# A change to a kernel

A Trainium2 kernel in raw Bass. Each change is traced through the code before it is run; then its result is given, and at the end why.

## The inputs

From the reference program:

~~~python
kernel_name = 'mk_hybrid_d1_jaxref_r8_4ddf9f'
~~~

The reference program's inputs, by name, type and shape:

~~~text
L0_attn_a_x: float32 [8, 512, 128]
L0_attn_a_Wq: float32 [128, 128]
L0_attn_a_Wk: float32 [128, 128]
L0_attn_a_Wv: float32 [128, 128]
L0_attn_a_Wo: float32 [128, 128]
L0_attn_b_Wq: float32 [6, 128, 128]
L0_attn_b_bq: float32 [6, 128]
L0_attn_b_Wk: float32 [6, 128, 128]
L0_attn_b_bk: float32 [6, 128]
L0_attn_b_Wv: float32 [6, 128, 128]
L0_attn_b_bv: float32 [6, 128]
L0_attn_b_Wo: float32 [6, 128, 128]
L0_attn_b_bo: float32 [6, 128]
L0_attn_b_ln1_w: float32 [6, 128]
L0_attn_b_ln1_b: float32 [6, 128]
L0_attn_b_W1: float32 [6, 128, 512]
L0_attn_b_b1: float32 [6, 512]
L0_attn_b_W2: float32 [6, 512, 128]
L0_attn_b_b2: float32 [6, 128]
L0_attn_b_ln2_w: float32 [6, 128]
L0_attn_b_ln2_b: float32 [6, 128]
L0_attn_b_lnf_w: float32 [128]
L0_attn_b_lnf_b: float32 [128]
L0_ffn_w_gate: float32 [352, 128]
L0_ffn_w_up: float32 [352, 128]
L0_ffn_w_down: float32 [128, 352]
~~~

## The kernel

This version passes the check below. Parts that the changes do not touch are left out, as marked.

~~~python
from contextlib import ExitStack
import concourse.bass as bass
import numpy as np
from concourse import mybir
P = 128
F32 = mybir.dt.float32
F32R = mybir.dt.float32r
BF16 = mybir.dt.bfloat16
I32 = mybir.dt.int32
ALU = mybir.AluOpType
ACT = mybir.ActivationFunctionType
AX_X = mybir.AxisListType.X
BATCH, SEQ, D = 8, 512, 128
NT = SEQ // P
LAYERS, HEADS, DFF, INNER = 6, 16, 512, 352
HD = D // HEADS
ITEMS = LAYERS * BATCH
NCH = DFF // P
EPS_LN, EPS_ATTN = 1e-5, 1e-6
QBLK = 16
CHUNKS = [(0, 128), (128, 128), (256, INNER - 256)]
IPAD = 384
XBLK, HBLK = D // QBLK, INNER // QBLK
# ... lines 24 to 75 left out
class Sem:
    def __init__(self, handle, per, ahead):
        self.h, self.per, self.ahead = handle, per, ahead
    def now(self, t, k=None):
        return (t + self.ahead) * self.per + (self.per if k is None else k)
    def prev(self, t):
        return (t + self.ahead) * self.per
# ... lines 83 to 97 left out
def of_batch(tile, b):
    if isinstance(b, int):
        return tile[:, b, :]
    return tile[:, bass.ds(b, 1), :].rearrange("p o n -> p (o n)")
# ... lines 102 to 105 left out
def over_block(scale, n):
    return scale.unsqueeze(2).broadcast_to([P, n, QBLK])
def layers_kernel(nc, x, wq, wk, wv, wo, bwqkvo, bw1, bw2, bbias, bcols, brows, wgate, wup, wdown,
                  consts, out):
    ctx = ExitStack()
    with ctx:
        def sb(name, shape, dt=F32):
            return ctx.enter_context(nc.sbuf_tensor(name, shape, dt))
        primed = []
        def sem(name, per=1, ahead=1):
            s = Sem(ctx.enter_context(nc.semaphore(name)), per, ahead)
            if ahead:
                primed.append(s)
            return s
        def plain(name):
            return ctx.enter_context(nc.semaphore(name))
        X = sb("X", [P, BATCH, SEQ])
# ... lines 123 to 125 left out
        maskb = sb("maskb", [P, 2, P], BF16)
        neg_half = sb("neg_half", [P, NT])
        ident = C[:, C_IDENT:C_IDENT + P]
        BSTATS = sb("BSTATS", [P, 4, NT, 6])
# ... lines 130 to 135 stand in the diff
        XSC = sb("XSC", [P, NT * XBLK])
        XIN = sb("XIN", [P, NT * XBLK])
        XF = sb("XF", [P, SEQ])
        PS = ctx.enter_context(nc.psum_tensor("PS", [P, 8, 512], F32))
# ... lines 140 to 145 left out
        loaded = plain("loaded")
        wq_loaded = plain("wq_loaded")
        stage_done = plain("stage_done")
        dve_step = plain("dve_step")
# ... lines 150 to 155 stand in the diff
        mid_scaled = sem("mid_scaled")
        mid_shifted = sem("mid_shifted")
        x_ready = sem("x_ready")
        wscaled = plain("wscaled")
        wquant = plain("wquant")
        wturned = plain("wturned")
        wcopied = plain("wcopied")
        def stage_end(eng, n):
# ... lines 164 to 169 stand in the diff
            "x_quant": sem("f_x_quant"),
            "x_turned": sem("f_x_turned"),
            "x_feat": sem("f_x_feat"),
            "gate_up": sem("f_gate_up", NT),
            "silu": sem("f_silu", NT),
# ... lines 175 to 180 left out
            "h_feat": sem("f_h_feat", NT),
# ... lines 182 to 185 left out
        WA = sb("WA", [P, LAYERS, 3 * P])
        W2A = sb("W2A", [P, LAYERS, NCH * P])
        ROWS = sb("ROWS", [P, 4 * LAYERS + 2, P])
        COLS = sb("COLS", [P, LAYERS, 3 + NCH])
        BQN = sb("BQN", [P, LAYERS, 1])
        BQP = sb("BQP", [P, LAYERS, 1])
        BROW = sb("BROW", [5 * LAYERS, P])
        BPART = sb("BPART", [5 * LAYERS, 3, P], BF16)
        BIASW = sb("BIASW", [P, LAYERS, 5 * P], BF16)
# ... lines 195 to 197 left out
        AXN = sb("AXN", [P, SEQ])
# ... lines 199 to 202 left out
        a = {
            "xn": sem("a_xn"),
            "xn_turned": sem("a_xn_turned"),
# ... lines 206 to 246 left out
        PT = shared("PT", [P, GROUPS, PCOLS])
# ... lines 248 to 253 left out
        XB = sb("XB", [P, BATCH, SEQ])
        XP = sb("XP", [P, SEQ])
        XT = sb("XT", [P, SEQ])
# ... lines 257 to 285 left out
        b = {
            "x_loaded": sem("b_x_loaded", 16, 3),
            "w1_loaded": sem("b_w1_loaded", 16, 3),
            "x_turned": sem("b_x_turned", 1, 3),
            "x_feat": sem("b_x_feat", 1, 3),
# ... lines 291 to 329 left out
        def dve_scales(step, src, n, scale, inverse):
            step(nc.vector.tensor_reduce(scale, blocks(src), AX_X, ALU.max, apply_absolute_value=True))
            step(nc.vector.tensor_scalar(scale, scale, 1.0 / 6.0, 1e-12, ALU.mult, ALU.max))
            step(nc.vector.reciprocal(inverse, scale))
            return nc.vector.tensor_scalar(inverse, inverse, JUST_BELOW_1, None, ALU.mult)
        def dve_round(step, src, power, rounded):
            step(nc.vector.tensor_scalar(power.bitcast(I32), src.bitcast(I32), EXP_BITS, None, ALU.bitwise_and))
            step(nc.vector.tensor_scalar(power, power, 1.0, ROUND_C, ALU.max, ALU.mult))
            step(nc.vector.tensor_tensor(rounded, power, src, ALU.add))
# ... lines 339 to 355 left out
        def weights_pool(pool):
            pool.wait_ge(wscaled, 1)
            nc.gpsimd.tensor_tensor(blocks(Wraw), blocks(Wraw), over_block(Winverse, WBLK), ALU.mult).then_inc(wquant, 1)
            pool.wait_ge(wscaled, 2)
            nc.gpsimd.tensor_tensor(blocks(Wraw), blocks(Wraw), over_block(Wscale, WBLK), ALU.mult).then_inc(wquant, 1)
# ... lines 361 to 376 left out
        def biases_dve(dve, step):
            dve.wait_ge(loaded, LOADS * 16)
            step(nc.vector.memset(BIASW[:].bitcast(I32), 0))
            step(nc.vector.memset(ones3[:].bitcast(I32), 0))
            nc.vector.memset(ones3[0:3, :], 1.0)
            nc.vector.memset(VB[:, :, P:P + 1], 1.0)
            nc.vector.tensor_scalar(BQN[:, :, 0], COLS[:, :, 2 + NCH], -1.0, None, ALU.mult)
            nc.vector.tensor_scalar(BQP[:, :, 0], COLS[:, :, 2 + NCH], 1.0, None, ALU.add)
            brest = XN[0:5 * LAYERS, 0:P]
            step(nc.vector.tensor_copy(BPART[:, 0, :], BROW[:]))
            step(nc.vector.tensor_tensor(brest, BROW[:], BPART[:, 0, :], ALU.subtract))
            step(nc.vector.tensor_copy(BPART[:, 1, :], brest))
            split = nc.vector.tensor_tensor(BPART[:, 2, :], brest, BPART[:, 1, :], ALU.subtract)
            step(split)
            dve.sem_inc(bias_split, 1)
        def token_stats(dve, step, k, src, done):
            dve.sem_inc(held, 1)
# ... lines 394 to 403 stand in the diff
                last = nc.vector.tensor_scalar(dst[:, i * P:(i + 1) * P], src[:, i * P:(i + 1) * P],
                                               BMV[:, k, i, 0:1], RSB[:, k, i:i + 1], ALU.subtract, ALU.mult)
            return last
        def ffn_dve(dve, step, first, mid):
            before_b, behind_b = mid == 0, mid == BATCH
            inputs = first + BATCH
# ... lines 410 to 433 stand in the diff
                dve.wait_ge(f["x_scaled"].h, f["x_scaled"].now(t))
                dve_round(step, XN[:], XP[:], XT[:]).then_inc(f["x_rounded"].h, 1)
            def hidden_scales(t, pair):
                for i in (2 * pair, 2 * pair + 1):
                    dve.wait_ge(f["h_turned"].h, f["h_turned"].now(t - 1, i + 1))
                    dve.wait_ge(f["silu"].h, f["silu"].now(t, i + 1))
                    nc.vector.tensor_tensor(H[:, i, :], SG[:, i, :], bank(2 + 2 * (i % 2), INNER), ALU.mult) \
# ... lines 441 to 451 left out
            def residual(b, t):
                dve.wait_ge(f["down"].h, f["down"].now(t))
                xs = of_batch(X[:], b)
                nc.vector.tensor_tensor(xs, xs, bank(7), ALU.add).then_inc(f["added"].h, 1)
            def slot(b, t, before, after, after2):
                hidden_scales(t, 0)
                if after:
                    in_norm(b + 1)
                if after2 and behind_b:
                    mid_norm(b + 2)
                hidden_scales(t, 1)
                if after:
                    front_scales(b + 1, t + 1)
                if before:
# ... lines 466 to 501 stand in the diff
                    slot(b, b + first, True, True, True)
# ... lines 503 to 520 stand in the diff
                xb = of_batch(XB[:], b)
                nc.gpsimd.tensor_tensor(tiles(xb), tiles(xb), per_token(ROWS[:, 4 * LAYERS, :]), ALU.mult) \
                    .then_inc(mid_scaled.h, 1)
                pool.wait_ge(mid_scaled.h, mid_scaled.now(b))
                pool.sem_inc(held, 1)
                nc.gpsimd.tensor_tensor(tiles(xb), tiles(xb), per_token(ROWS[:, 4 * LAYERS + 1, :]), ALU.add) \
                    .then_inc(mid_shifted.h, 1)
            def times(buf, scale, n):
                return nc.gpsimd.tensor_tensor(blocks(buf), blocks(buf), over_block(scale, n), ALU.mult)
            def scaled(name, t, k, buf, inverse, n):
                pool.wait_ge(f[name + "_scales"].h, f[name + "_scales"].now(t, k))
                times(buf, inverse, n).then_inc(f[name + "_scaled"].h, 1)
            def quant(name, t, k, dst, src, scale, n):
                pool.wait_ge(f[name + "_rounded"].h, f[name + "_rounded"].now(t, k))
                nc.gpsimd.tensor_tensor(blocks(dst), blocks(src), over_block(scale, n), ALU.mult) \
                    .then_inc(f[name + "_quant"].h, 1)
# ... lines 537 to 539 left out
            def slot(b, t, before, after, after2):
                scaled("h", t, 1, h_part(H, 0), HIN[:, 0:n], n)
                if after:
                    in_root(b + 1)
                if after2 and behind_b:
                    mid_root(b + 2)
                scaled("h", t, 2, h_part(H, 1), HIN[:, n:2 * n], n)
                if after:
                    scaled("x", t + 1, 1, XN[:], XIN[:], NT * XBLK)
                if after:
                    quant("x", t + 1, 1, XN[:], XT[:], XSC[:], NT * XBLK)
                if before and before_b:
                    mid_root(b - 1)
                if after2 and behind_b:
                    attnb_affine(b + 2)
                quant("h", t, 1, h_part(H, 0), h_part(HR, 0), HSC[:, 0:n], n)
                quant("h", t, 2, h_part(H, 1), h_part(HR, 1), HSC[:, n:2 * n], n)
            def ahead(k):
# ... lines 558 to 563 stand in the diff
                    attnb_affine(0)
                    mid_root(1)
# ... lines 566 to 586 stand in the diff
                nc.scalar.activation(XF[:], bank(0), ACT.Copy).then_inc(f["x_feat"].h, 1)
            def silu(t, i):
                act.wait_ge(f["gated"].h, f["gated"].now(t - 1, i + 1))
                act.wait_ge(f["gate_up"].h, f["gate_up"].now(t, i + 1))
                nc.scalar.activation(SG[:, i, :], bank(1 + 2 * (i % 2), INNER), ACT.Silu).then_inc(f["silu"].h, 1)
            def h_feat(t, i):
                act.wait_ge(f["down"].h, f["down"].now(t - 1, i + 1))
                act.wait_ge(f["h_turned"].h, f["h_turned"].now(t, i + 1))
                last = CHUNKS[-1][1]
# ... lines 596 to 623 stand in the diff
                pe.wait_ge(f["x_quant"].h, f["x_quant"].now(t))
                for i in range(NT):
                    last = nc.tensor.transpose(PS[:, 0, i * P:(i + 1) * P], XN[:, i * P:(i + 1) * P], ident)
                last.then_inc(f["x_turned"].h, 1)
            def gate_up(t, i):
                pe.wait_ge(f["x_feat"].h, f["x_feat"].now(t))
# ... lines 630 to 634 left out
            def h_turned(t, i):
                pe.wait_ge(f["h_quant"].h, f["h_quant"].now(t, i // 2 + 1))
                pe.wait_ge(f["h_feat"].h, f["h_feat"].now(t, i - 1) if i >= 2 else f["h_feat"].now(t - 1, i + 3))
# ... lines 638 to 640 left out
            def down(t, i):
                pe.wait_ge(f["h_feat"].h, f["h_feat"].now(t, i + 1))
                if i == 0:
                    pe.wait_ge(f["added"].h, f["added"].prev(t))
# ... lines 645 to 648 left out
            def slot(t, before, after):
                gate_up(t, 2)
                if before:
                    h_turned(t - 1, 2)
                    h_turned(t - 1, 3)
                gate_up(t, 3)
                if before:
                    down(t - 1, 2)
                    down(t - 1, 3)
                if after:
                    x_turned(t + 1)
                    gate_up(t + 1, 0)
                h_turned(t, 0)
                h_turned(t, 1)
                if after:
                    gate_up(t + 1, 1)
                down(t, 0)
                down(t, 1)
            x_turned(first)
            gate_up(first, 0)
            gate_up(first, 1)
            slot(first, False, True)
            with pe.Fori(1, BATCH - 1) as b:
                slot(b + first, True, True)
            last = first + BATCH - 1
            slot(last, True, False)
# ... lines 675 to 682 left out
        def attn_sync(sync):
            def spread(u, g):
                sync.wait_ge(a["kx"].h, a["kx"].now(u))
                sync.sem_inc(held, 1)
# ... lines 687 to 691 left out
            with sync.Fori(0, BATCH - 1) as n:
# ... lines 693 to 696 left out
        def attn_batches(eng, body, step=None, n=0):
            body(0, True, False)
            with eng.Fori(1, BATCH - 1) as k:
# ... lines 700 to 705 left out
        def attn_pe(pe):
# ... lines 707 to 739 left out
            def mixed(u, g, n):
                pe.wait_ge(a["exps"].h, a["exps"].now(u))
                pe.wait_ge(a["v_ext"].h, a["v_ext"].now(n))
                pe.wait_ge(a["mix_copied"].h, a["mix_copied"].prev(u))
# ... lines 744 to 750 left out
            def turn(src):
                for i in range(NT):
                    last = nc.tensor.transpose(PS[:, 7, i * P:(i + 1) * P], src[:, i, :], ident)
# ... lines 754 to 769 left out
            def xn_turned(n):
                pe.wait_ge(a["xn"].h, a["xn"].now(n))
                turn(tiles(AXN[:])).then_inc(a["xn_turned"].h, 1)
# ... lines 773 to 797 left out
            def body(n, first, last):
                for g in range(GROUPS):
# ... lines 800 to 802 left out
                    for pair in range(PAIRS):
                        for k in range(3):
# ... lines 805 to 819 left out
                            if g == 0:
# ... lines 821 to 825 left out
                                if job == 5 and not last:
# ... lines 827 to 830 left out
                                    xn_turned(n + 1)
# ... lines 832 to 839 left out
                    if some_after:
# ... lines 841 to 845 left out
                        elif g == 1 and not last:
                            free_after("v_tok", n + 1)
                        elif slots_after:
# ... lines 849 to 858 left out
            xn_turned(0)
# ... lines 860 to 876 left out
            n = BATCH - 1
            free_after("normed", GROUPS * n + GROUPS - 2)
            mix_turned(GROUPS * n + GROUPS - 1)
            free_after("normed", GROUPS * n + GROUPS - 1)
            o_turned(n)
            projected(n)
        def attn_act(act):
            def copy_out(made, t, dst, gives, scale=1.0):
                act.wait_ge(a[made].h, a[made].now(t))
                nc.scalar.activation(dst, bank(7), ACT.Copy, scale=scale).then_inc(a[gives].h, 1)
            def exps(u, pair, k):
                act.wait_ge(a["scores_t"].h, a["scores_t"].now(u, 3 * pair + k + 1))
                if pair == 0 and k == 0:
                    act.wait_ge(a["mixed"].h, a["mixed"].prev(u))
                two = slice(2 * pair, 2 * pair + 2)
                dst, src = {0: (PT[:, two, 0:512], PS[:, 3:5, :]),
                            1: (PT[:, two, 1024:PCOLS], PS[:, 5, :].rearrange("p (h n) -> p h n", h=2)),
                            2: (PT[:, two, 512:1024], PS[:, 3:5, :])}[k]
                nc.scalar.activation(dst, src, ACT.Exp).then_inc(a["exps"].h, 1)
            def mix_copied(u):
                act.wait_ge(a["mixed"].h, a["mixed"].now(u))
                act.wait_ge(a["mix_turned"].h, a["mix_turned"].prev(u))
# ... lines 899 to 901 left out
            def kx(u, g):
                act.wait_ge(a["kz"].h, a["kz"].prev(u))
                copy_out("k_slots", u, KX[:, g % 2, :], "kx")
            def xn_feat(n):
                act.wait_ge(a["v_proj"].h, a["v_proj"].prev(n))
                copy_out("xn_turned", n, AXF[:], "xn_feat")
            def v_tok(n):
                act.wait_ge(a["v_ext"].h, a["v_ext"].prev(n))
# ... lines 910 to 940 left out
            qx(0, 0)
            kx(0, 0)
            qx(1, 1)
            kx(1, 1)
            weights_act(act)
            attn_batches(act, body)
            mix_copied(GROUPS * BATCH - 1)
            copy_out("o_turned", BATCH - 1, OFEAT[:], "o_feat")
        def attn_dve(dve, step, ahead):
            def xn_stats(n):
                token_stats(dve, step, 2, of_batch(X[:], n), in_stats)
            def xn(n):
                dve.wait_ge(a["xn_turned"].h, a["xn_turned"].prev(n))
                token_normal(dve, 2, n, in_rstd, AXN[:], of_batch(X[:], n)).then_inc(a["xn"].h, 1)
            def low(n, which, scale):
                hi = "qk"[which] + "_hi"
                dve.wait_ge(a[hi].h, a[hi].now(n))
                nc.vector.scalar_tensor_tensor(QKHL[:, 2 * which + 1, :], bank(7), scale,
                                               QKHL[:, 2 * which, :].bitcast(F32), ALU.mult, ALU.subtract) \
                    .then_inc(a["qk"[which] + "_lo"].h, 1)
            def maxed(u, pair, k):
                dve.wait_ge(a["scores"].h, a["scores"].now(u, 3 * pair + k + 1))
                if pair == 0 and k == 0:
                    dve.wait_ge(a["neg_max"].h, a["neg_max"].prev(u))
                two = slice(2 * pair, 2 * pair + 2)
                for i, src in {0: [(3, PS[:, 0:2, 0:512])], 1: [(1, PS[:, 2, :].rearrange("p (h n) -> p h n", h=2))],
                               2: [(2, PS[:, 0:2, 0:384]), (0, PS[:, 0:2, 384:512])]}[k]:
                    last = nc.vector.tensor_reduce(NMX[:, i, two], src, AX_X, ALU.max, negate=True)
                last.then_inc(a["maxed"].h, 1)
            def neg_max(u):
                dve.wait_ge(a["maxed"].h, a["maxed"].now(u))
                dve.wait_ge(a["max_turned"].h, a["max_turned"].prev(u))
# ... lines 973 to 980 left out
            def normed(u, g):
# ... lines 982 to 986 left out
                nc.vector.tensor_tensor(OTOK[:, :, SLOT * g:SLOT * (g + 1)].rearrange("p t (s d) -> p t s d", d=HD),
                                        turned[:, :, :, 0:HD], RSUM[:].unsqueeze(3).broadcast_to([P, NT, GROUPS, HD]),
                                        ALU.mult).then_inc(a["normed"].h, 1)
                dve.wait_ge(a["normed"].h, a["normed"].now(u))
            def added(n):
                dve.wait_ge(a["projected"].h, a["projected"].now(n))
                xs = of_batch(X[:], n)
# ... lines 994 to 1031 left out
            dve.wait_ge(xs_loaded, 16)
            for pair in range(PAIRS):
                for k in range(3):
                    maxed(0, pair, k)
            neg_max(0)
            qxm(0, 0)
            attn_batches(dve, body, step, ATTN_DVE_STEPS)
# ... lines 1039 to 1044 stand in the diff
                pool.wait_ge(a["v_tok"].h, a["v_tok"].now(n))
                pool.wait_ge(a["mixed"].h, a["mixed"].prev(GROUPS * n))
                pool.sem_inc(held, 1)
                nc.gpsimd.tensor_copy(VX[:, :, :, 0:HD], VT[:].rearrange("p t (h d) -> p t h d", d=HD)) \
                    .then_inc(a["v_ext"].h, 1)
            token_rstd(pool, 2, 0, in_stats, in_rstd)
            weights_pool(pool)
            v_ext(0)
            with pool.Fori(1, BATCH) as n:
                token_rstd(pool, 2, n, in_stats, in_rstd)
# ... lines 1055 to 1060 left out
        def rows_of(kind, t):
            k = kind * LAYERS + t // BATCH
# ... lines 1063 to 1065 left out
        def attnb_slots(eng, slot, step=None, n=0, ahead=None):
            for t in range(3):
                slot(t, True, t >= 1, t >= 2, False)
            with eng.Fori(3, ITEMS) as t:
                if step:
                    step.enter(t - 3, n)
                slot(t, True, True, True, True)
            if step:
                step.leave(ITEMS - 3)
            for t in range(ITEMS, ITEMS + 3):
                if ahead:
                    ahead(t - ITEMS)
                slot(t, False, t == ITEMS, t <= ITEMS + 1, True)
            if ahead:
                ahead(3)
        PIECES = [(0, 4), (1, 0), (2, 5), (3, 1)]
        def attnb_sync(sync):
            def head(t):
                sync.wait_ge(b["q_made"].h, b["q_made"].prev(t))
                sync.sem_inc(held, 1)
                sync.dma_start(WQS[:], bwqkvo[bass.ds(t // BATCH, 1), 0].rearrange("o i n -> i (o n)")) \
                    .then_inc(b["wq_loaded"].h, 16)
                sync.wait_ge(b["x_turned"].h, b["x_turned"].prev(t))
                sync.sem_inc(held, 1)
                sync.wait_ge(b["x_out"].h, b["x_out"].now(t - BATCH))
                sync.sem_inc(held, 1)
                sync.dma_start(BX[:], of_batch(XB[:], t % BATCH)).then_inc(b["x_loaded"].h, 16)
            def tail(u):
                sync.wait_ge(b["hidden"].h, b["hidden"].prev(u))
                sync.sem_inc(held, 1)
                sync.dma_start(W1S[:], bw1[bass.ds(u // BATCH, 1)].rearrange("o i n -> i (o n)")) \
                    .then_inc(b["w1_loaded"].h, 16)
# ... lines 1098 to 1103 stand in the diff
            tail(ITEMS - 1)
        def attnb_pe(pe):
            def turn(src):
                for i in range(NT):
                    last = nc.tensor.transpose(PS[:, 0, i * P:(i + 1) * P], src[:, i, :], ident)
# ... lines 1109 to 1115 left out
            def slot(t, new, mix, rest, out):
                s, u = t - 1, t - 2
                if new:
                    pe.wait_ge(b["o_feat"].h, b["o_feat"].now(u))
                    pe.wait_ge(b["x_loaded"].h, b["x_loaded"].now(t))
                    turn(tiles(BX[:])).then_inc(b["x_turned"].h, 1)
# ... lines 1122 to 1129 left out
                if new:
                    pe.wait_ge(b["x_feat"].h, b["x_feat"].now(t))
# ... lines 1132 to 1180 left out
                    last.then_inc(b["projected"].h, 1)
                if rest:
                    down(u, 1)
# ... lines 1184 to 1190 stand in the diff
                nc.scalar.activation(HT[:, c, :], bank(k), ACT.Relu,
                                     bias=layer(COLS, u, 0)[:, 2 + c:3 + c]).then_inc(b["relu_act"].h, 1)
            KV4 = PS[:, 2:4, :].rearrange("p b (i n) -> p (b i) n", i=2)
            def slot(t, new, mix, rest, out):
                s, u = t - 1, t - 2
                if new:
                    act.wait_ge(b["x_turned"].h, b["x_turned"].now(t))
                    act.wait_ge(b["kv_made"].h, b["kv_made"].prev(t))
                    nc.scalar.activation(BXF[:], bank(0), ACT.Copy).then_inc(b["x_feat"].h, 1)
                    act.wait_ge(b["q_made"].h, b["q_made"].now(t))
                    act.wait_ge(b["q_elu"].h, b["q_elu"].prev(t))
                    nc.scalar.activation(EXQ[:], bank(1), ACT.Relu, scale=-1.0, bias=layer(BQN, t, 0)) \
                        .then_inc(b["q_min"].h, 1)
                    act.wait_ge(b["q_min"].h, b["q_min"].now(t))
                    nc.scalar.activation(EXQ[:], EXQ[:], ACT.Exp, scale=-1.0).then_inc(b["q_exp"].h, 1)
                if rest:
                    act.wait_ge(b["x1_turned"].h, b["x1_turned"].now(u))
                    act.wait_ge(b["hidden"].h, b["hidden"].prev(u))
                    nc.scalar.activation(X1F[:], bank(0), ACT.Identity, scale=layer(COLS, u, 0)[:, 0:1],
                                         bias=layer(COLS, u, 0)[:, 1:2]).then_inc(b["x1_feat"].h, 1)
                if rest:
                    for c, k in PIECES:
                        if c != 1:
                            relu(u, c, k)
                if mix:
                    act.wait_ge(b["o_turned"].h, b["o_turned"].now(s))
                    act.wait_ge(b["projected"].h, b["projected"].prev(s))
                    nc.scalar.activation(OF[:], bank(0), ACT.Copy).then_inc(b["o_feat"].h, 1)
                if new:
                    act.wait_ge(b["kv_made"].h, b["kv_made"].now(t))
                    act.wait_ge(b["k_elu"].h, b["k_elu"].prev(t))
                    nc.scalar.activation(EXK[:], KV4[:, :, 0:P], ACT.Relu, scale=-1.0).then_inc(b["k_min"].h, 1)
                    act.wait_ge(b["kv"].h, b["kv"].now(s))
# ... lines 1224 to 1230 stand in the diff
            def normal(kind, k, u, dst, src):
                token_normal(dve, k, u, b[kind + "_rstd"], dst, src).then_inc(b[kind].h, 1)
            NUM4 = PS[:, 6:8, :].rearrange("p b (i n) -> p (b i) n", i=2)
            K4 = PS[:, 2:4, :].rearrange("p b (i n) -> p (b i) n", i=2)[:, :, 0:P]
            def slot(t, new, mix, rest, out):
                s, u, w = t - 1, t - 2, t - 3
                if rest:
                    dve.wait_ge(b["projected"].h, b["projected"].now(u))
                    dve.wait_ge(b["ln1"].h, b["ln1"].prev(u))
                    nc.vector.tensor_tensor(RES[:], bank(4), of_batch(XB[:], u % BATCH), ALU.add) \
# ... lines 1241 to 1243 left out
                if mix:
                    dve.wait_ge(b["kv"].h, b["kv"].now(s))
                    dve.wait_ge(b["attended"].h, b["attended"].prev(s))
                    step(nc.vector.tensor_copy(KSUM[:], PS[:, 4, P:P + 1]))
                    nc.vector.tensor_tensor(KVM[:, 0:P], PS[:, 4, 0:P], C[:, C_BLOCKS:C_BLOCKS + P], ALU.mult)
                    nc.vector.tensor_scalar(KVM[:, P:P + HEADS], C[:, C_HEADOF:C_HEADOF + HEADS], KSUM[:], None,
                                            ALU.mult).then_inc(b["kv_masked"].h, 1)
                if rest:
                    dve.wait_ge(b["x1_turned"].h, b["x1_turned"].prev(u))
                    dve.wait_ge(b["x1_tok"].h, b["x1_tok"].prev(u))
                    normal("ln1", 0, u, XH1[:], RES[:])
                if out:
                    dve.wait_ge(b["y"].h, b["y"].now(w))
                    dve.wait_ge(b["x1_tok"].h, b["x1_tok"].now(w))
                    dve.wait_ge(b["ln2"].h, b["ln2"].prev(w))
                    nc.vector.tensor_tensor(RES2[:], bank(5), of_batch(X1T[:], w % 2), ALU.add) \
# ... lines 1260 to 1262 left out
                if mix:
# ... lines 1264 to 1266 left out
                    dve.wait_ge(b["o_turned"].h, b["o_turned"].prev(s))
                    nc.vector.tensor_tensor(OB[:].rearrange("p t (h d) -> p t h d", d=HD),
                                            NUM4[:, :, 0:P].rearrange("p t (h d) -> p t h d", d=HD),
                                            DEN[:].unsqueeze(3).broadcast_to([P, NT, HEADS, HD]), ALU.mult) \
# ... lines 1271 to 1276 left out
                if rest:
                    dve.wait_ge(b["hidden"].h, b["hidden"].now(u, 2))
                    dve.wait_ge(b["y"].h, b["y"].prev(u))
                    nc.vector.tensor_scalar(HT[:, 1, :], bank(0), layer(COLS, u, 0)[:, 3:4], 0.0,
                                            ALU.add, ALU.max).then_inc(b["relu_dve"].h, 1)
                if out:
                    dve.wait_ge(b["x_out"].h, b["x_out"].prev(w))
# ... lines 1284 to 1289 left out
            attnb_slots(dve, slot, step, ATTNB_DVE_STEPS, ahead)
        def attnb_pool(pool, ahead):
            def rstd(kind, k, u):
                token_rstd(pool, k, u, b[kind + "_stats"], b[kind + "_rstd"])
            def affine(dst, src, w, bias, t, mid):
                nc.gpsimd.tensor_tensor(tiles(AFF[:]), tiles(src), per_token(rows_of(w, t)), ALU.mult).then_inc(mid.h, 1)
                pool.wait_ge(mid.h, mid.now(t))
                return nc.gpsimd.tensor_tensor(tiles(dst), tiles(AFF[:]), per_token(rows_of(bias, t)), ALU.add)
            def slot(t, new, mix, rest, out):
                u, w = t - 2, t - 3
                if rest:
                    rstd("ln1", 0, u)
                    pool.wait_ge(b["ln1"].h, b["ln1"].now(u))
                    pool.wait_ge(b["y_added"].h, b["y_added"].now(u - 2))
                    pool.wait_ge(b["x_out"].h, b["x_out"].prev(u - 1))
                    affine(of_batch(X1T[:], u % 2), XH1[:], 0, 1, u, b["x1_mid"]).then_inc(b["x1_tok"].h, 1)
                if out:
                    rstd("ln2", 1, w)
                    pool.wait_ge(b["ln2"].h, b["ln2"].now(w))
                    pool.wait_ge(b["x1_tok"].h, b["x1_tok"].now(u) if rest else b["x1_tok"].now(w))
                    affine(of_batch(XB[:], w % BATCH), XH2[:], 2, 3, w, b["x_mid"]).then_inc(b["x_out"].h, 1)
            attnb_slots(pool, slot, ahead=ahead)
        block = ctx.enter_context(nc.Block())
        @block.sync
        def _(sync):
            for s in primed:
                sync.sem_inc(s.h, s.per * s.ahead)
            sync.dma_start(C[:], consts[:, 0:C_EXACT]).then_inc(c_loaded, 16)
            x_tok = x.rearrange("b (t p) f -> p b t f", p=P)
            sync.dma_start(tiles(X[:, 0, :]), x_tok[:, 0]).then_inc(x0_loaded, 16)
# ... lines 1320 to 1322 left out
            for w, src in enumerate((wgate, wup)):
                for c, (c0, cn) in enumerate(CHUNKS):
                    sync.dma_start(Wraw[0:cn, (3 * w + c) * P:(3 * w + c + 1) * P], src[c0:c0 + cn, :]).then_inc(wq_loaded, 16)
            sync.dma_start(Wraw[:, 6 * P:6 * P + INNER], wdown).then_inc(wq_loaded, 16)
            sync.dma_start(X[:, 1:BATCH, :].rearrange("p b (t f) -> p b t f", t=NT), x_tok[:, 1:BATCH]) \
# ... lines 1328 to 1340 left out
            for part in range(3):
                for k in range(5):
                    sync.dma_start(BIASW[part:part + 1, :, k * P:(k + 1) * P],
                                   BPART[k * LAYERS:(k + 1) * LAYERS, part, :]).then_inc(bias_laid, 16)
# ... lines 1345 to 1348 left out
            with sync.Fori(0, BATCH) as k:
                sync.wait_ge(f["added"].h, f["added"].now(k + BATCH))
                sync.dma_start(out[bass.ds(k, 1)].rearrange("o (t p) f -> p (o t) f", p=P),
                               tiles(of_batch(X[:], k))).then_inc(f["stored"], 16)
            sync.wait_ge(f["stored"], 16 * BATCH)
        @block.gpsimd
        def _(pool):
            nc.gpsimd.memset(NMR[:], 0.0)
# ... lines 1357 to 1368 stand in the diff
        @block.vector
        def _(dve):
            step = Steps(dve, dve_step)
            nc.vector.memset(neg_half[:], -0.5)
            nc.vector.memset(KZ[:].bitcast(I32), 0)
            last = CHUNKS[-1][1]
# ... lines 1375 to 1389 stand in the diff
            stage_end(pe, 1)
            ffn_pe(pe, 0)
            stage_end(pe, 2)
            attnb_pe(pe)
            stage_end(pe, 3)
# ... lines 1395 to 1408 stand in the diff
def arrays(**given):
    g = {name.removeprefix("L0_"): np.asarray(a) for name, a in given.items()}
    laid = {
# ... lines 1412 to 1415 left out
        "bcols": np.concatenate([g["attn_b_ln1_w"][:, None], g["attn_b_ln1_b"][:, None],
                                 g["attn_b_b1"].reshape(LAYERS, NCH, P),
# ... lines 1418 to 1424 left out
def kernel(**inputs):
# ... lines 1426 to 1428 left out
    laid = arrays(**inputs)
# ... lines 1430 to 1435 left out
~~~

## The check

Each version is built for the chip and then run in the instruction-level simulator with its race detector on. The run must end, and the outputs must be finite and agree with the reference within bounds. A version can fail by a data race, a semaphore race, a deadlock, NaN or inf, wrong values, a read of memory that it has not written, or a refusal by the build. The simulator fills memory that was never written with NaN and refuses most reads of bytes that still belong to an earlier tile.

## Change 1, to the kernel above

~~~diff
--- before.py
+++ after.py
@@ -130,6 +130,8 @@
         BMV = sb("BMV", [P, 4, NT, 2])
         BVEPS = sb("BVEPS", [P, 4, NT])
         RSB = sb("RSB", [P, 4, NT])
+        BNM = sb("BNM", [P, 4, NT])
+        BNMR = sb("BNMR", [P, 4, NT])
         WIN = sb("WIN", [P, 2, IPAD])
         WDN = sb("WDN", [P, 3, P])
         XN = sb("XN", [P, SEQ])
@@ -150,6 +152,8 @@
         held = plain("held")
         in_stats = sem("in_stats")
         in_rstd = sem("in_rstd")
+        in_shift = sem("in_shift")
+        mid_shift = sem("mid_shift")
         mid_stats = sem("mid_stats")
         mid_rstd = sem("mid_rstd")
         mid_normal = sem("mid_normal")
@@ -164,6 +168,7 @@
             eng.drain().then_inc(stage_done, 1)
             eng.wait_ge(stage_done, 5 * n)
         f = {
+            "x_normal": sem("f_x_normal"),
             "x_scales": sem("f_x_scales"),
             "x_scaled": sem("f_x_scaled"),
             "x_rounded": sem("f_x_rounded"),
@@ -394,10 +399,22 @@
             step(*[nc.vector.bn_stats(BSTATS[:, k, i, :], src[:, i * P:(i + 1) * P]) for i in range(NT)])
             dve.sem_inc(held, 1)
             step(*[nc.vector.bn_aggr(BMV[:, k, i, :], BSTATS[:, k, i, :]) for i in range(NT)])
+            if k >= 2:
+                nc.vector.tensor_scalar(BNM[:, k, :], BMV[:, k, :, 0], -1.0, None, ALU.mult)
             nc.vector.tensor_scalar(BVEPS[:, k, :], BMV[:, k, :, 1], EPS_LN, None, ALU.add).then_inc(done.h, 1)
         def token_rstd(pool, k, t, stats, done):
             pool.wait_ge(stats.h, stats.now(t))
             nc.gpsimd.tensor_tensor(RSB[:, k, :], BVEPS[:, k, :], neg_half[:], ALU.pow).then_inc(done.h, 1)
+        def token_shift(pool, k, t, rstd, done):
+            pool.wait_ge(rstd.h, rstd.now(t))
+            nc.gpsimd.tensor_tensor(BNMR[:, k, :], BNM[:, k, :], RSB[:, k, :], ALU.mult).then_inc(done.h, 1)
+        def act_normal(act, k, t, shift, dst, src):
+            act.wait_ge(shift.h, shift.now(t))
+            act.sem_inc(held, 1)
+            for i in range(NT):
+                last = nc.scalar.activation(dst[:, i * P:(i + 1) * P], src[:, i * P:(i + 1) * P], ACT.Identity,
+                                            scale=RSB[:, k, i:i + 1], bias=BNMR[:, k, i:i + 1])
+            return last
         def token_normal(dve, k, t, rstd, dst, src):
             dve.wait_ge(rstd.h, rstd.now(t))
             for i in range(NT):
@@ -410,24 +427,22 @@
             def in_norm(b):
                 if behind_b:
                     dve.wait_ge(x_ready.h, x_ready.now(b))
+                dve.wait_ge(f["x_normal"].h, f["x_normal"].now(b + first - 1))
                 token_stats(dve, step, 2, of_batch(X[:], b), in_stats)
             def mid_norm(b, early=False):
                 if early:
                     dve.wait_ge(b_["x_out"].h, b_["x_out"].now(ITEMS - BATCH + b))
+                dve.wait_ge(mid_normal.h, mid_normal.now(b + mid - 1))
                 if before_b:
                     dve.wait_ge(f["added"].h, f["added"].now(b + first))
                 token_stats(dve, step, 3, of_batch((X if before_b else XB)[:], b), mid_stats)
-            def mid_out(b):
-                token_normal(dve, 3, b + mid, mid_rstd, of_batch(XB[:], b), of_batch((X if before_b else XB)[:], b)) \
-                    .then_inc(mid_normal.h, 1)
             def attnb_added(b):
                 dve.wait_ge(mid_shifted.h, mid_shifted.now(b))
                 dve.sem_inc(held, 1)
                 xs = of_batch(X[:], b)
                 nc.vector.tensor_tensor(xs, xs, of_batch(XB[:], b), ALU.add).then_inc(x_ready.h, 1)
             def front_scales(b, t):
-                dve.wait_ge(f["x_turned"].h, f["x_turned"].prev(t))
-                step(token_normal(dve, 2, b + inputs, in_rstd, XN[:], of_batch(X[:], b)))
+                dve.wait_ge(f["x_normal"].h, f["x_normal"].now(t))
                 dve.wait_ge(f["x_quant"].h, f["x_quant"].prev(t))
                 dve_scales(step, XN[:], NT * XBLK, XSC[:], XIN[:]).then_inc(f["x_scales"].h, 1)
             def front_round(t):
@@ -466,36 +481,31 @@
                     residual(b - 1, t - 1)
                 if after:
                     front_round(t + 1)
-                if after2 and behind_b:
-                    mid_out(b + 2)
                 if before and before_b:
                     mid_norm(b - 1)
                 hidden_round(t, 0)
-                if before and before_b:
-                    mid_out(b - 1)
                 hidden_round(t, 1)
                 if after2 and behind_b:
                     attnb_added(b + 2)
             def ahead(k):
                 if before_b:
-                    in_norm(0)
-                    front_scales(0, first)
+                    if k == 0:
+                        in_norm(0)
+                        front_scales(0, first)
+                    else:
+                        front_round(first)
                 elif k == 0:
                     mid_norm(0, True)
                 elif k == 1:
-                    mid_out(0)
                     mid_norm(1, True)
                 elif k == 2:
-                    mid_out(1)
                     attnb_added(0)
                     in_norm(0)
+                    attnb_added(1)
+                    front_scales(0, first)
                 else:
-                    front_scales(0, first)
-                    attnb_added(1)
                     front_round(first)
             def layer_itself():
-                if before_b:
-                    front_round(first)
                 slot(0, first, False, True, True)
                 with dve.Fori(1, BATCH - 2) as b:
                     step.enter(b - 1, FFN_DVE_STEPS)
@@ -503,18 +513,20 @@
                 step.leave(BATCH - 3)
                 slot(BATCH - 2, first + BATCH - 2, True, True, False)
                 slot(BATCH - 1, first + BATCH - 1, True, False, False)
+            def behind():
                 residual(BATCH - 1, first + BATCH - 1)
                 if before_b:
                     mid_norm(BATCH - 1)
-                    mid_out(BATCH - 1)
-            return ahead, layer_itself
+            return ahead, layer_itself, behind
         def ffn_pool(pool, first, mid):
             before_b, behind_b = mid == 0, mid == BATCH
             inputs = first + BATCH
             def in_root(b):
                 token_rstd(pool, 2, b + inputs, in_stats, in_rstd)
+                token_shift(pool, 2, b + inputs, in_rstd, in_shift)
             def mid_root(b):
                 token_rstd(pool, 3, b + mid, mid_stats, mid_rstd)
+                token_shift(pool, 3, b + mid, mid_rstd, mid_shift)
             def attnb_affine(b):
                 pool.wait_ge(mid_normal.h, mid_normal.now(b + mid))
                 pool.sem_inc(held, 1)
@@ -558,6 +570,7 @@
                 if before_b:
                     in_root(0)
                     scaled("x", first, 1, XN[:], XIN[:], NT * XBLK)
+                    quant("x", first, 1, XN[:], XT[:], XSC[:], NT * XBLK)
                 elif k == 0:
                     mid_root(0)
                 elif k == 1:
@@ -566,21 +579,26 @@
                 elif k == 2:
                     attnb_affine(1)
                     in_root(0)
+                    scaled("x", first, 1, XN[:], XIN[:], NT * XBLK)
                 else:
-                    scaled("x", first, 1, XN[:], XIN[:], NT * XBLK)
                     quant("x", first, 1, XN[:], XT[:], XSC[:], NT * XBLK)
             def layer_itself():
-                if before_b:
-                    quant("x", first, 1, XN[:], XT[:], XSC[:], NT * XBLK)
                 slot(0, first, False, True, True)
                 with pool.Fori(1, BATCH - 2) as b:
                     slot(b, b + first, True, True, True)
                 slot(BATCH - 2, first + BATCH - 2, True, True, False)
                 slot(BATCH - 1, first + BATCH - 1, True, False, False)
-                if before_b:
-                    mid_root(BATCH - 1)
-            return ahead, layer_itself
-        def ffn_act(act, first):
+            def behind():
+                mid_root(BATCH - 1)
+            return ahead, layer_itself, behind
+        def ffn_act(act, first, mid):
+            before_b, behind_b = mid == 0, mid == BATCH
+            def x_normal(b, t):
+                act.wait_ge(f["x_turned"].h, f["x_turned"].prev(t))
+                act_normal(act, 2, t, in_shift, XN[:], of_batch(X[:], b)).then_inc(f["x_normal"].h, 1)
+            def mid_out(b):
+                act_normal(act, 3, b + mid, mid_shift, of_batch(XB[:], b), of_batch((X if before_b else XB)[:], b)) \
+                    .then_inc(mid_normal.h, 1)
             def x_feat(t):
                 act.wait_ge(f["gate_up"].h, f["gate_up"].prev(t))
                 act.wait_ge(f["x_turned"].h, f["x_turned"].now(t))
@@ -596,28 +614,46 @@
                 nc.scalar.activation(HF[:, i, 0:2 * P], bank(5 + i % 2, 2 * P), ACT.Copy)
                 nc.scalar.activation(HF[0:last, i, 2 * P:3 * P], PS[0:last, 5 + i % 2, 2 * P:3 * P], ACT.Copy) \
                     .then_inc(f["h_feat"].h, 1)
-            def slot(t, before, after):
+            def slot(b, t, before, after, after2):
                 silu(t, 2)
                 if before:
                     h_feat(t - 1, 2)
                     h_feat(t - 1, 3)
                 silu(t, 3)
                 if after:
+                    x_normal(b + 1, t + 1)
+                if after2 and behind_b:
+                    mid_out(b + 2)
+                if after:
                     x_feat(t + 1)
                     silu(t + 1, 0)
+                if before and before_b:
+                    mid_out(b - 1)
                 h_feat(t, 0)
                 h_feat(t, 1)
                 if after:
                     silu(t + 1, 1)
-            x_feat(first)
-            silu(first, 0)
-            silu(first, 1)
-            slot(first, False, True)
-            with act.Fori(1, BATCH - 1) as b:
-                slot(b + first, True, True)
-            slot(first + BATCH - 1, True, False)
-            h_feat(first + BATCH - 1, 2)
-            h_feat(first + BATCH - 1, 3)
+            def ahead(k):
+                if before_b:
+                    x_normal(0, first)
+                elif k < 2:
+                    mid_out(k)
+                elif k == 2:
+                    x_normal(0, first)
+            def layer_itself():
+                x_feat(first)
+                silu(first, 0)
+                silu(first, 1)
+                slot(0, first, False, True, True)
+                with act.Fori(1, BATCH - 2) as b:
+                    slot(b, b + first, True, True, True)
+                slot(BATCH - 2, first + BATCH - 2, True, True, False)
+                slot(BATCH - 1, first + BATCH - 1, True, False, False)
+                h_feat(first + BATCH - 1, 2)
+                h_feat(first + BATCH - 1, 3)
+            def behind():
+                mid_out(BATCH - 1)
+            return ahead, layer_itself, behind
         def ffn_pe(pe, first):
             def x_turned(t):
                 pe.wait_ge(f["x_feat"].h, f["x_feat"].prev(t))
@@ -1039,6 +1075,7 @@
             biases_dve(dve, step)
             ahead(0)
             normed(GROUPS * BATCH - 1, GROUPS - 1)
+            ahead(1)
             added(BATCH - 1)
         def attn_pool(pool):
             def v_ext(n):
@@ -1098,6 +1135,7 @@
             head(0)
             tail(0)
             head(1)
+            sync.wait_ge(mid_normal.h, mid_normal.now(BATCH - 1))
             with sync.Fori(2, ITEMS) as t:
                 head(t)
                 tail(t - 1)
@@ -1184,7 +1222,7 @@
                     down(u, 2)
                     down(u, 3).then_inc(b["y"].h, 1)
             attnb_slots(pe, slot)
-        def attnb_act(act):
+        def attnb_act(act, ahead):
             def relu(u, c, k):
                 act.wait_ge(b["hidden"].h, b["hidden"].now(u, c + 1))
                 act.wait_ge(b["y"].h, b["y"].prev(u))
@@ -1224,7 +1262,7 @@
                     nc.scalar.activation(VB[:, :, 0:P], KV4[:, :, P:2 * P], ACT.Copy).then_inc(b["v_copied"].h, 1)
                     act.wait_ge(b["k_min"].h, b["k_min"].now(t))
                     nc.scalar.activation(EXK[:], EXK[:], ACT.Exp, scale=-1.0).then_inc(b["k_exp"].h, 1)
-            attnb_slots(act, slot)
+            attnb_slots(act, slot, ahead=ahead)
         def attnb_dve(dve, step, ahead):
             def stats(kind, k, src):
                 token_stats(dve, step, k, src, b[kind + "_stats"])
@@ -1357,12 +1395,13 @@
             nc.gpsimd.memset(VX[:, :, :, HD + 1:SLOT], 0.0)
             nc.gpsimd.memset(VX[:, :, :, HD:HD + 1], 1.0)
             attn_pool(pool)
-            ahead, ffn = ffn_pool(pool, 0, 0)
+            ahead, ffn, behind = ffn_pool(pool, 0, 0)
             ahead(0)
             stage_end(pool, 1)
             ffn()
             stage_end(pool, 2)
-            ahead, ffn = ffn_pool(pool, BATCH, BATCH)
+            behind()
+            ahead, ffn, _ = ffn_pool(pool, BATCH, BATCH)
             attnb_pool(pool, ahead)
             stage_end(pool, 3)
             ffn()
@@ -1375,15 +1414,17 @@
             for w in range(2):
                 weights_padded = nc.vector.memset(Wraw[last:P, (3 * w + 2) * P:(3 * w + 3) * P], 0.0)
             step(weights_padded)
-            ahead, ffn = ffn_dve(dve, step, 0, 0)
+            ahead, ffn, behind = ffn_dve(dve, step, 0, 0)
             attn_dve(dve, step, ahead)
             stage_end(dve, 1)
             ffn()
             stage_end(dve, 2)
-            ahead, ffn = ffn_dve(dve, step, BATCH, BATCH)
+            behind()
+            ahead, ffn, behind = ffn_dve(dve, step, BATCH, BATCH)
             attnb_dve(dve, step, ahead)
             stage_end(dve, 3)
             ffn()
+            behind()
         @block.tensor
         def _(pe):
             attn_pe(pe)
@@ -1395,14 +1436,18 @@
             ffn_pe(pe, BATCH)
         @block.scalar
         def _(act):
+            ahead, ffn, behind = ffn_act(act, 0, 0)
             attn_act(act)
+            ahead(0)
             stage_end(act, 1)
-            ffn_act(act, 0)
+            ffn()
             stage_end(act, 2)
-            attnb_act(act)
+            behind()
+            ahead, ffn, _ = ffn_act(act, BATCH, BATCH)
+            attnb_act(act, ahead)
             stage_end(act, 3)
-            ffn_act(act, BATCH)
-FFN_DVE_STEPS = 35
+            ffn()
+FFN_DVE_STEPS = 34
 ATTNB_DVE_STEPS = 19
 LOADS = 10
 ATTN_DVE_STEPS = 16
~~~

### Trace

1. The diff, hunk by hunk.
- New SBUF tensors BNM and BNMR, [P, 4, NT] fp32.
- New semaphores in_shift, mid_shift and f["x_normal"], each with per 1 and ahead 1, so each is primed to 1.
- token_stats writes BNM for k >= 2. New token_shift (Pool, BNMR = BNM*RSB) and act_normal (ScalarE, Identity with scale RSB and bias BNMR).
- ffn_dve: in_norm waits on x_normal of the item before, mid_norm on mid_normal of the item before. mid_out is gone. front_scales no longer normalises; it waits for x_normal. ahead, layer_itself and behind are rearranged.
- ffn_pool: in_root and mid_root gain token_shift; quant moves into ahead; the last mid_root moves to behind.
- ffn_act: gains x_normal (writes XN), mid_out (writes XB), ahead and behind.
- attn_dve: ahead(1) is added after the last normed.
- attnb_sync gains a wait on mid_normal; attnb_act gains ahead.
- The engine blocks call ahead and behind; FFN_DVE_STEPS goes from 35 to 34.

2. New tensors. NT is 4, so each is 4*4*4 = 64 bytes per partition and growth is small. `scale=RSB[:, k, i:i + 1], bias=BNMR[:, k, i:i + 1]` are [128,1] SBUF pointers, a form the Trainium skill's ScalarE page lists for ACTIVATE. Pool reads and writes only SBUF here. These operands are legal.

3. Is BNM complete when Pool reads it? It is written after `step(*[nc.vector.bn_aggr(...)])` and before the BVEPS instruction that increments in_stats. token_shift waits in_rstd, which follows in_stats. The Trainium skill calls the VectorE queue strict FIFO, and BNM precedes the signalling instruction. It is written before it is read, for both k = 2 and k = 3.

4. Can BNM, RSB or BNMR be overwritten under a reader? in_norm(b+1) first waits `f["x_normal"].now(b + first)` (the call has index b+1). That increment is on the last of the ScalarE reads of RSB and BNMR, which themselves wait for in_shift. New stats, and hence new RSB and BNMR, come only after it. mid_norm does the same with mid_normal. This closes.

5. Counts. now(t) = (t+1)+1 = t+2, prev(t) = t+1. in_norm(0) with first = 0 waits now(-1) = 1, met by priming. x_normal(0, 0) waits in_shift.now(0) = 2, which the first token_shift gives; attention's token_rstd calls do not touch in_shift. For first = 8, in_norm(0) waits now(7) = 9, that is 1 + 8 increments. The counts agree.

6. XN. x_normal(0) writes XN, which `brest = XN[0:5 * LAYERS, 0:P]` also uses. biases_dve precedes ahead(0) on VectorE, and x_normal follows in_norm(0)'s in_stats through Pool, so the write is ordered. Later writes wait `f["x_turned"].prev(t)`, after PE's read.

7. Steps. A loop slot loses exactly one step, `step(token_normal(...))` in front_scales; mid_out had none. 35 - 1 = 34 fits.

8. First entry into the first FFN, with the engines' orders written out. VectorE, at the tail of attn_dve:
`biases_dve`, `ahead(0)`, `normed(GROUPS * BATCH - 1, GROUPS - 1)`, `ahead(1)`, `added(BATCH - 1)`.
ahead(0) with before_b and k == 0 runs `in_norm(0)` and then `front_scales(0, first)`. The latter begins `dve.wait_ge(f["x_normal"].h, f["x_normal"].now(t))`, with t = 0: the value must reach 2. Priming gives 1. The missing increment is x_normal(0, 0) on ScalarE.

9. Where does ScalarE issue x_normal(0, 0)? The block is `attn_act(act)` and then `ahead(0)`. attn_act ends with `mix_copied(GROUPS * BATCH - 1)` and `copy_out("o_turned", BATCH - 1, OFEAT[:], "o_feat")`. copy_out waits `a[made].now(t)`, o_turned of the last batch. So x_normal(0, 0) cannot issue before PE has done o_turned(7).

10. What does PE need for o_turned(7)? The tail of attn_pe is `mix_turned(GROUPS * n + GROUPS - 1)`, `free_after("normed", GROUPS * n + GROUPS - 1)`, `o_turned(n)` with n = 7. That names normed index GROUPS*8 - 1, precisely the one VectorE issues after ahead(0). The body of free_after is left out. Its name, and bank 7 being read by normed and written again by the next turn, make it a wait for that normed; OTOK's last slots are also written by this normed. VectorE's only printed call for that index is the one after ahead(0).

11. The ring is then: VectorE in front_scales waits for ScalarE's x_normal(0); ScalarE waits in copy_out for PE's o_turned(7); PE waits for normed(GROUPS*8 - 1); VectorE has that instruction behind the wait it is stuck in. Could the prime be spare credit for normed? The index waits through now, which counts the prime plus all increments through that index, so it is one short. Could Pool break it? Pool only produces in_rstd and in_shift, then waits for x_scales in scaled("x", ...). No other instruction increments x_normal. Before the change the same front_scales needed only in_rstd from Pool, so no ring existed.

12. The second entry, briefly. VectorE's ahead(2) does attnb_added(0), in_norm(0), attnb_added(1), front_scales(0); Pool's ahead(2) does attnb_affine(1), in_root(0), scaled; ScalarE's ahead(2) does x_normal after slot ITEMS+1. That ScalarE slot needs ln1 of the last item, which VectorE issued in its own slot ITEMS+1, before ahead(2). No ring there.

13. Moved residual(7) after stage 2: it reads bank 7 while attnb_pe starts. The numerators at banks 6 and 7 presumably need kv_masked, a later VectorE instruction, but the matmul lines are left out. mid_out(7) writes XB[7]; sync's heads 0 and 1 read XB[0] and XB[1], and the new mid_normal wait stands before head(2).

14. Weighing. The ring in steps 8 to 11 holds on every schedule, since each engine meets its waits in program order, and it comes at the end of attention, before any FFN output. An unseen link is free_after's body, and the data flow into o_turned demands that wait. The forecast is a hang in which VectorE, ScalarE and PE wait on one another.

Verdict before the run: it deadlocks (chance of passing: 4 in 100).

### Result

The version deadlocked.

~~~text
DeadlockException: Deadlock detected!
simulate(): machine quiescent with 8 timeline(s) still parked — deadlock:
  Core 0: DVE waits for ACT, ACT waits for PE, PE waits for DVE.
  The program has branches, so an instruction said to be still to come may never run.
  Core 0: DVE is stuck at I-1388 (EventSemaphore, just before kernel.py:336): f_x_normal (Sem123) is 1 and must be >= 2. ACT I-5736 (Activation, kernel.py:415) would add 1, but comes 5 instructions after I-5729, where ACT is stuck; 7 more instructions would add to it.
  Core 0: ACT is stuck at I-5729 (Activation, kernel.py:922): a_o_turned (Sem155) is 8 and must be >= 9. PE I-4457 (Matmult, kernel.py:789) would add 1, but comes 4 instructions after I-4453, where PE is stuck.
  Core 0: PE is stuck at I-4453 (EventSemaphore, just before kernel.py:789): a_normed (Sem174) is 32 and must be >= 33. DVE I-1399 (TensorTensor, kernel.py:1023) would add 1, but comes 6 instructions after I-1388, where DVE is stuck.
  Core 0: SP is stuck at I-244 (EventSemaphore, just before kernel.py:1381): stage_done (Sem106) is 1 and must be >= 5. PL I-400 (Drain, just before kernel.py:541) would add 1, but comes 2 instructions after I-397, where PL is stuck; 13 more instructions would add to it.
  Core 0: PL is stuck at I-397 (TensorTensor, kernel.py:541): f_x_scales (Sem124) is 1 and must be >= 2. DVE I-1395 (TensorScalarPtr, kernel.py:339) would add 1, but comes 4 instructions after I-1388, where DVE is stuck; 7 more instructions would add to it.
~~~

## Trying a fix

Steps 8 to 11 found this ring: f_x_normal at 1 of 2 stops DVE, a_o_turned at 8 of 9 stops ACT, a_normed at 32 of 33 stops PE. The first entry's `front_scales(0, first)` must follow the last `normed`, so it belongs in `ahead(1)`, before `front_round`.

~~~diff
--- before.py
+++ after.py
@@ -492,6 +492,6 @@
                     if k == 0:
                         in_norm(0)
+                    else:
                         front_scales(0, first)
-                    else:
                         front_round(first)
                 elif k == 0:
~~~

VectorE now issues the last normed before it waits for x_normal, so PE turns o, ScalarE reaches x_normal(0), and front_scales, Pool's scaled, front_round and quant follow in turn. The moved steps lie outside every loop, so FFN_DVE_STEPS keeps 34. The risk is a fault hidden until now in the later stages: the moved residual, the second entry or left-out users of XN. Their printed waits close, so a pass is likely. Chance of passing: 82 in 100.

The patched version passed the check.

The run confirms the whole patched version in the simulator; it was not run on a chip. The patch cures the fault by order alone and adds no wait. `front_scales` of item 0 now comes after the last `normed`; `added(BATCH - 1)` already stood behind both `front_scales` and `front_round` in change 1. ScalarE's normalising stays whole. The check shows nothing else to mend.

## Why change 1 failed

The deciding rule comes from code and message: each engine meets its waits in program order, so a wait may not stand before an instruction of its own engine on which its producer depends. Before the change VectorE normalised item 0 itself and needed nothing from ScalarE there. A chip would hang too: the Trainium skill names an unsatisfiable set of semaphore waits as a cause of hangs, and PE's reordering covers only LDWEIGHTS.

The trace in hindsight. The forecast was right, with the right cause; steps 8 to 11 decided it.

Step 11 is false in "No other instruction increments x_normal": the message counts 7 more instructions that would add to it, and sync's priming adds 1. None of those seven precedes I-5736 on ScalarE, so the ring stands.

Step 10 rested on the left-out body of `free_after` and guessed that `normed` reads bank 7. The result settles the PE wait, not the bank. Step 13's doubt about bank 7 rests on left-out matmul lines; the patched version leaves that `residual` where it is, and passes.

To carry over. When work moves to another engine and its old engine now waits for the result, write out all engines' program order around that wait, and check that the new producer does not stand behind a wait that needs something the waiting engine issues later.
